# Transformer stack with several attention layers, low-rank and expert layers

A Trainium2 kernel in raw Bass, and a series of changes to it. Each change is traced through the code, then its result is given.

The kernel carries eight blocks of 128 tokens in `x` through six add-and-normalise stages: two opening attention layers, a routed low-rank layer, two attention stages looped over eight groups, and a routed expert layer. The sync engine streams weight chunks through the five slots of `raw`; the scalar engine and a subtracting engine split each chunk into a high and a low part, and `mm3` multiplies the parts in three matmuls. The tensor engine writes into the eight banks of `ps`, which the scalar and vector engines evacuate, while gpsimd works on SBUF tiles only. Everything is ordered by explicit semaphores that count upward through the whole kernel, with tables such as `NORMS`, `TURNS` and `ADDS` giving each stage its starting count.

## The inputs

The reference program's inputs, by name, type and shape:

~~~text
x: float32 [8, 128, 512]
ctx_4096: float32 [8, 128, 512]
L0_attn_Wqkv: float32 [512, 384]
L0_attn_bqkv: float32 [384]
L0_attn_Wo: float32 [128, 512]
L0_attn_bo: float32 [512]
L0_ffn_W: float32 [512, 512]
L0_ffn_b: float32 [512]
L0_ffn_A: float32 [64, 512]
L0_ffn_B: float32 [512, 64]
L0_ffn_gate_w: float32 [4, 512]
L0_ffn_gate_b: float32 [4]
L1_attn_wq: float32 [512, 4096]
L1_attn_wk: float32 [512, 1024]
L1_attn_wv: float32 [512, 1024]
L1_attn_wo: float32 [4096, 512]
L1_xattn_Wq: float32 [512, 4096]
L1_xattn_bq: float32 [4096]
L1_xattn_Wkv: float32 [512, 2048]
L1_xattn_bkv: float32 [2048]
L1_xattn_Wo: float32 [4096, 512]
L1_xattn_bo: float32 [512]
L1_ffn_gate_w: float32 [8, 512]
L1_ffn_lora_A: float32 [8, 64, 512]
L1_ffn_lora_B: float32 [8, 512, 64]
~~~

## The kernel

This version passes the check below. Parts that the changes do not touch are left out, as marked.

~~~python
from contextlib import ExitStack
import concourse.bass as bass
from concourse import mybir
F32 = mybir.dt.float32
F32R = mybir.dt.float32r
U32 = mybir.dt.uint32
ALU = mybir.AluOpType
ACT = mybir.ActivationFunctionType
AX = mybir.AxisListType
P = 128
B = 8
D = 512
NC = D // P
TOK = B * P
HALF = TOK // 2
HB = B // 2
HD = 128
GROUPS = 8
REP = 4
TILES = 2 + REP
WT = TILES * D
WO = NC * D
NT, NO = WT // D, WO // D
RING = 5
K_TILE, V_TILE = 0, NT - 1
L0_K, L0_Q, L0_V, L0_RANKS, L0_OUT, L0_B = range(NT)
SLOT_ATTN, SLOT_XATTN, SLOT_MOE = 1, 1 + GROUPS, 1 + 2 * GROUPS
SLOTS = SLOT_MOE + 1
XH, XD = 8, 16
LR, NE0 = 64, 4
NE = 8
SCALE = float(HD) ** -0.5
EPS = 1e-5
NEG = -1e30
C_ID, C_COS, C_SIN, C_CAUSAL, C_BLOCK, C_GROUP, C_SEG, C_IOTA, C_POW = 0, 128, 256, 384, 512, 640, 648, 712, 720
CONSTS = 728
R_BO0, R_B1, R_BO5, R_GATE = 0, D, 2 * D, 3 * D
ROWS = 3 * D + 8
def build(nc, x_in, ctx_in, w_tile, w_out, biases, consts, rows, out):
    with ExitStack() as stack:
        def sb(name, shape, dt=F32):
            return stack.enter_context(nc.sbuf_tensor(name, shape, dt))
        def sem(name):
            return stack.enter_context(nc.semaphore(name))
# ... lines 45 to 52 left out
        KT = sb("KT", [P, TOK])
        VT = sb("VT", [P, 2, HALF])
# ... lines 55 to 79 left out
        ps = stack.enter_context(nc.psum_tensor("ps", [P, 8, D], F32))
# ... lines 81 to 87 left out
        def four(ap):
            return ap.rearrange("p (a b) -> p a b", a=4)
# ... lines 90 to 102 left out
        NORMS = [B * k for k in range(6)]
        HALVES = [2 * k for k in range(6)]
        TURNS = {0: 0, 2: B, 3: 2 * B, 4: 3 * B, 5: 4 * B}
        ADDS = {0: 0, 1: B, 2: 2 * B, 5: 3 * B}
        BIASES = {0: 0, 2: B, 4: 2 * B}
        out_done = sem("out_done")
        def load_tile_chunk(sp, s, k):
            sp.dma_start(raw[:, (k + NO) % RING, :], w_tile[bass.ds(s, 1), k].rearrange("a p n -> p (a n)"))\
                .then_inc(raw_in[(k + NO) % RING], 16)
        def load_out_chunk(sp, s, k):
            sp.dma_start(raw[:, k, :], w_out[bass.ds(s, 1), k].rearrange("a p n -> p (a n)")).then_inc(raw_in[k], 16)
        def load_out_part(sp, s):
            for k in range(NO):
                sp.wait_ge(t_lo, s * NT + k + 2)
                load_out_chunk(sp, s, k)
        def load_next_tile_part(sp, s):
            for k in range(NT):
                if k == 0:
                    sp.wait_ge(t_lo, s * NT + NT)
                elif k < NT - 1:
                    sp.wait_ge(o_lo, s * NO + k)
                else:
                    sp.wait_ge(t_lo, s * NT + NT + 1)
                load_tile_chunk(sp, s + 1, k)
        def split_tile_hi(act, s, k, used=None):
            p = (k + NO) % RING
            act.wait_ge(raw_in[p], s * 32 + (32 if k == NT - 1 else 16))
            if used is not None:
                act.wait_ge(*used)
            act.activation(wth[:, k * D:(k + 1) * D], raw[:, p, :], ACT.Copy).then_inc(t_hi, 1)
        def split_tile_lo(pool, s, k):
            c = slice(k * D, (k + 1) * D)
            pool.wait_ge(t_hi, s * NT + k + 1)
            pool.tensor_tensor(wtl[:, c], raw[:, (k + NO) % RING, :], wth[:, c].bitcast(F32), ALU.subtract)\
                .then_inc(t_lo, 1)
        def split_out_hi(act, s, k):
            act.wait_ge(raw_in[k], s * 32 + 32)
            if k == 0 and not (isinstance(s, int) and s == 0):
                act.wait_ge(o_used, s)
            act.activation(woh[:, k * D:(k + 1) * D], raw[:, k, :], ACT.Copy).then_inc(o_hi, 1)
        def split_out_lo(eng, s, k):
            c = slice(k * D, (k + 1) * D)
            eng.wait_ge(o_hi, s * NO + k + 1)
            eng.tensor_tensor(wol[:, c], raw[:, k, :], woh[:, c].bitcast(F32), ALU.subtract).then_inc(o_lo, 1)
        def mm3(pe, o, wh, wl, xh, xl, first, last, before=None):
            mm = pe.matmul(o, wl, xh, start=first, stop=False)
            if before is not None:
                mm.then_inc(before, 1)
            pe.matmul(o, wh, xl, start=False, stop=False)
            return pe.matmul(o, wh, xh, start=False, stop=last)
        def wt_tile(w, c, t):
            return w[:, t * D + c * P:t * D + (c + 1) * P]
# ... lines 155 to 160 left out
        def turn_bank(k, b):
            return (pS if k in (attn.k, xattn.k) and b >= HB else pA)[b % 2]
        def turn_pe(pe, k, b):
            if k == 0:
                pe.wait_ge(x_loaded[b], 16)
            else:
                pe.wait_ge(normed, NORMS[k - 1] + b + 1)
            if b >= 2:
                pe.wait_ge(xt_lo, TURNS[k] + b - 1)
            for c in range(NC):
                t = pe.transpose(turn_bank(k, b)[:, c * P:(c + 1) * P], x[:, b, c * P:(c + 1) * P], ident)
            t.then_inc(xt_turned, 1)
        def turn_act(act, k, b):
            act.wait_ge(xt_turned, TURNS[k] + b + 1)
            act.activation(xTh[:, :, b * P:(b + 1) * P], four(turn_bank(k, b)), ACT.Copy).then_inc(xt_hi, 1)
        def turn_dve(dve, k, b):
            dve.wait_ge(xt_hi, TURNS[k] + b + 1)
            dve.tensor_tensor(xTl[:, :, b * P:(b + 1) * P], four(turn_bank(k, b)),
                              xTh[:, :, b * P:(b + 1) * P].bitcast(F32), ALU.subtract).then_inc(xt_lo, 1)
        def residual_bias(pool, k, b, loads):
            if b == 0:
                pool.wait_ge(row_in, 16 * loads)
            pool.wait_ge(xt_turned, TURNS[k] + b + 1)
            pool.tensor_tensor(x[:, b, :], x[:, b, :], row[:, 0:D], ALU.add).then_inc(res_ready, 1)
        def norm_stats(dve, k, b, summed=None):
            if summed is None:
                dve.wait_ge(added, ADDS[k] + b + 1)
            dve.bn_stats(stats[:, b, :], x[:, b, :]).then_inc(stat_ready, 1)
            dve.wait_ge(stat_ready, NORMS[k] + b + 1)
            dve.bn_aggr(mv[:, b, :], stats[:, b, :]).then_inc(mv_ready, 1)
            if b % HB == HB - 1:
                h = slice(b - HB + 1, b + 1)
                dve.wait_ge(mv_ready, NORMS[k] + b + 1)
                if k < 2:
                    dve.tensor_scalar(shift[:, h], mv[:, h, 0], -1.0, None, ALU.mult)
                dve.tensor_scalar(vare[:, h], mv[:, h, 1], EPS, None, ALU.add).then_inc(var_ready, 1)
        def norm_pow(pool, k, half):
            h = slice(half * HB, (half + 1) * HB)
            pool.wait_ge(var_ready, HALVES[k] + half + 1)
            pool.tensor_tensor(rstd[:, h], vare[:, h], cst[:, C_POW:C_POW + HB], ALU.pow).then_inc(rstd_ready, 1)
        def norm_shift(pool, k, half):
            h = slice(half * HB, (half + 1) * HB)
            pool.wait_ge(rstd_ready, HALVES[k] + half + 1)
            pool.tensor_tensor(shift[:, h], shift[:, h], rstd[:, h], ALU.mult).then_inc(shift_ready, 1)
        def norm_apply_act(act, k, half):
            act.wait_ge(shift_ready, HALVES[k] + half + 1)
            for b in range(half * HB, (half + 1) * HB):
                act.activation(x[:, b, :], x[:, b, :], ACT.Identity, bias=shift[:, b:b + 1], scale=rstd[:, b:b + 1])\
                    .then_inc(normed, 1)
        def norm_apply(dve, k, half):
            dve.wait_ge(rstd_ready, HALVES[k] + half + 1)
            for b in range(half * HB, (half + 1) * HB):
                dve.tensor_scalar(x[:, b, :], x[:, b, :], mv[:, b, 0:1], rstd[:, b:b + 1], ALU.subtract, ALU.mult)\
                    .then_inc(normed, 1)
        class Softmax:
            def __init__(self, name):
                self.scores = sem(name + "_scores")
                self.masked = sem(name + "_masked") if name == "ga" else None
                self.max = sem(name + "_max")
                self.bias = sem(name + "_bias")
                self.exp = sem(name + "_exp")
                self.recip = sem(name + "_recip")
                self.prob = sem(name + "_prob")
        def soft_max(dve, sf, u, n, mask, s_free=None):
            dve.wait_ge(sf.scores, u + 1)
            src = four(pS[n])
            if mask:
                dve.tensor_tensor(four(sm[:, n, :]), src, causal, ALU.add).then_inc(sf.masked, 1)
                dve.wait_ge(sf.masked, u + 1)
                src = four(sm[:, n, :])
            dve.tensor_reduce(nmax[:, n, :], src, AX.X, ALU.max, negate=True).then_inc(sf.max, 1)
            dve.wait_ge(sf.max, u + 1)
            dve.tensor_scalar(nbias[:, n, :], nmax[:, n, :], SCALE, None, ALU.mult).then_inc(sf.bias, 1)
        def soft_exp(act, sf, u, n, mask):
            act.wait_ge(sf.bias, u + 1)
            for h in range(4):
                src = (sm[:, n, :] if mask else pS[n])[:, h * P:(h + 1) * P]
                a = act.activation(prob[:, n, h * P:(h + 1) * P], src, ACT.Exp, bias=nbias[:, n, h:h + 1],
                                   scale=SCALE, accum_out=esum[:, n, h:h + 1])
            a.then_inc(sf.exp, 1)
        def soft_recip(dve, sf, u, n):
            dve.wait_ge(sf.exp, u + 1)
            dve.reciprocal(rsum[:, n, :], esum[:, n, :]).then_inc(sf.recip, 1)
        def soft_norm(pool, sf, u, n):
            pool.wait_ge(sf.recip, u + 1)
            pool.tensor_tensor(four(prob[:, n, :]), four(prob[:, n, :]),
                               rsum[:, n, :].unsqueeze(2).to_broadcast([P, 4, P]), ALU.mult).then_inc(sf.prob, 1)
        l0 = Softmax("l0")
        a_ready, a_free = sem("l0_tile_ready"), sem("l0_tile_copied")
        l0_vturned, l0_vcopied = sem("l0_vturned"), sem("l0_vcopied")
        l0_pturned, l0_pcopied = sem("l0_pturned"), sem("l0_pcopied")
        l0_o, l0_ohi, l0_olo, l0_y = sem("l0_o"), sem("l0_ohi"), sem("l0_olo"), sem("l0_y")
        L0_TILES = [(t, half) for half in range(2) for t in (L0_K, L0_Q, L0_V)]
        def l0_bank(j):
            return pY if j < 3 else pA[j % 2]
        def l0_dst(t, half):
            c = slice(half * HALF, (half + 1) * HALF)
            return {L0_K: KT[:, c], L0_V: VT[:, half, :], L0_Q: qT[:, 0, c]}[t]
        x2_exp, x2_num, x2_rden = sem("x2_exp"), sem("x2_num"), sem("x2_rden")
        x2_mul, x2_turned = sem("x2_mul"), sem("x2_turned")
        f_ah, f_acopied, f_aturned, f_hm = (sem("f_" + n) for n in ("ah", "acopied", "aturned", "hm"))
        f_step = sem("f_step")
        f_turned, f_hi, f_lo, f_y = (sem("f_" + n) for n in ("turned", "hi", "lo", "y"))
        e_gate, e_gcopied, e_gturned = sem("e_gate"), sem("e_gcopied"), sem("e_gturned")
        e_up, e_diff, e_exp, e_hw = (sem("e_" + n) for n in ("up", "diff", "exp", "hw"))
        GATE_BANK = [pT[0], pA[0]]
        e_step = sem("e_step")
        e_scale = sem("e_scale")
        e_turned, e_hi, e_lo, e_y = (sem("e_" + n) for n in ("turned", "hi", "lo", "y"))
# ... lines 270 to 275 left out
        def narrow_turn(pe, bank, half, n):
            for j in range(HB):
                t = pe.transpose(bank[:, j * P:j * P + n], prob[0:n, half, j * P:(j + 1) * P], ident[0:n, 0:n])
            return t
        def narrow_copy(act, bank, half, n):
            return act.activation(prob[0:n, half, :], bank[0:n, :], ACT.Copy)
        def cast4(ap, n):
            return ap.unsqueeze(2).to_broadcast([P, HB, n])
        def of_all(c, n):
            return cst[:, c:c + n].unsqueeze(1).to_broadcast([P, HB, n])
        def halves_of(bufs, half, rows=P):
            return bufs[2 * half][0:rows, :], bufs[2 * half + 1][0:rows, :]
        down_bufs = [PTh, PTl, OTh, OTl]
        def e_gates(pe, half):
            pe.wait_ge(xt_lo, TURNS[5] + (half + 1) * HB)
            if half == 0:
                pe.wait_ge(t_lo, SLOTS * NT)
            narrow_product(pe, GATE_BANK[half], half, NC * D, NE).then_inc(e_gate, 1)
        def e_gates_turn(pe, half):
            pe.wait_ge(e_gcopied, half + 1)
            narrow_turn(pe, GATE_BANK[half], half, NE).then_inc(e_gturned, 1)
        def e_gates_copy(act, half):
            act.wait_ge(e_gate, half + 1)
            narrow_copy(act, GATE_BANK[half], half, NE).then_inc(e_gcopied, 1)
        def e_hidden(pe, b):
# ... lines 301 to 304 left out
            for c in range(NC):
                w = slice(c * D, (c + 1) * D)
                mm = mm3(pe, pS[b % 2], xTh[:, c, xc], xTl[:, c, xc], wth[:, w], wtl[:, w], c == 0, c == NC - 1,
                         o_used if b == 1 and c == 0 else None)
            mm.then_inc(e_up, 1)
        def e_exps(act, half):
            act.wait_ge(e_diff, half + 1)
            act.activation(logit[:, :, :], logit[:, :, :], ACT.Exp).then_inc(e_exp, 1)
        def e_choose(dve, half):
            s0 = 14 * half
            lg = logit[:, :, :]
            bank = GATE_BANK[half].rearrange("p (j n) -> p j n", j=HB)[:, :, 0:NE]
            def first_best(n, src, one_hot, top, index):
                dve.tensor_reduce(top, src, AX.X, ALU.max).then_inc(e_step, 1)
                dve.wait_ge(e_step, n + 1)
                dve.tensor_tensor(below[:, :, :], src, cast4(top, NE), ALU.is_lt).then_inc(e_step, 1)
                dve.wait_ge(e_step, n + 2)
                dve.scalar_tensor_tensor(below[:, :, :], below[:, :, :], float(NE), of_all(C_IOTA, NE),
                                         ALU.mult, ALU.add).then_inc(e_step, 1)
                dve.wait_ge(e_step, n + 3)
                dve.tensor_reduce(index, below[:, :, :], AX.X, ALU.min).then_inc(e_step, 1)
                dve.wait_ge(e_step, n + 4)
                dve.tensor_tensor(one_hot, of_all(C_IOTA, NE), cast4(index, NE), ALU.is_equal).then_inc(e_step, 1)
                dve.wait_ge(e_step, n + 5)
            dve.wait_ge(e_gturned, half + 1)
            dve.tensor_reduce(best[:, 0, :], bank, AX.X, ALU.max, negate=True).then_inc(e_step, 1)
            dve.wait_ge(e_step, s0 + 1)
            dve.tensor_tensor(lg, bank, cast4(best[:, 0, :], NE), ALU.add).then_inc(e_diff, 1)
            dve.wait_ge(e_exp, half + 1)
            first_best(s0 + 1, lg, first[:, :, :], best[:, 1, :], best[:, 2, :])
            dve.scalar_tensor_tensor(second[:, :, :], first[:, :, :], -4.0, lg, ALU.mult, ALU.add)\
                .then_inc(e_step, 1)
            dve.wait_ge(e_step, s0 + 7)
            first_best(s0 + 7, second[:, :, :], second[:, :, :], best[:, 3, :], best[:, 4, :])
            dve.tensor_tensor(best[:, 5, :], best[:, 1, :], best[:, 3, :], ALU.add).then_inc(e_step, 1)
            dve.tensor_tensor(first[:, :, :], first[:, :, :], second[:, :, :], ALU.add).then_inc(e_step, 1)
            dve.wait_ge(e_step, s0 + 14)
            dve.reciprocal(best[:, 5, :], best[:, 5, :]).then_inc(e_scale, 1)
            dve.tensor_tensor(lg, lg, first[:, :, :], ALU.mult).then_inc(e_scale, 1)
            dve.wait_ge(e_scale, 3 * half + 2)
            dve.tensor_tensor(weight[:, half, :, :], lg, cast4(best[:, 5, :], NE), ALU.mult).then_inc(e_scale, 1)
# ... lines 346 to 360 left out
        TILES_OF = 2 * NT
        TURNS_AFTER = {3: (4, 5), 4: (6, 7)}
        NR = TILES_OF - 2
        NU = 2 + B
        STEP_TILES = [[0, 1, 2], [3, 4], [5], [6], [7], [8], [9], [10, 11]]
        def use(b):
            return b + 1 if b < 5 else b + 2
        V1_USE = 6
        def rope_index(j):
            return NR // 2 + j - (j > 5)
        def tile_dst(t, half):
            c = slice(half * HALF, (half + 1) * HALF)
            return KT[:, c] if t == K_TILE else VT[:, half, :] if t == V_TILE else qT[:, t - 1, c]
# ... lines 374 to 387 left out
        def pe_first(pe, g, tiles):
            for k in tiles:
                pe_first_tile(pe, g, k)
# ... lines 391 to 417 left out
            def turn_p(b):
                pe.wait_ge(sf.prob, i * B + b + 1)
                turn(use(b), prob[:, b % 2, :])
# ... lines 421 to 511 left out
            def split_high(n, o):
                act.wait_ge(g.turned, i * NU + n + 1)
                act.activation(o, four(pT[n % 2]), ACT.Copy).then_inc(g.t_hi, 1)
            def split_v(half):
                split_high(V1_USE if half else 0, Vh[:, half * HB:(half + 1) * HB, :])
# ... lines 517 to 527 left out
            def next_tile(k):
                split_tile_hi(act, i + (g.slot + 1), k, (g.tile_ready, i * TILES_OF + (NT + k + 1)))
            def out_chunks(ks):
                for k in ks:
                    split_out_hi(act, i + g.slot, k)
# ... lines 533 to 589 left out
            def split_low(n, o, hi):
                dve.wait_ge(g.t_hi, i * NU + n + 1)
                dve.tensor_tensor(o, four(pT[n % 2]), hi.bitcast(F32), ALU.subtract).then_inc(g.t_lo, 1)
            def split_v(half):
                h = slice(half * HB, (half + 1) * HB)
                split_low(V1_USE if half else 0, Vl[:, h, :], Vh[:, h, :])
            def split_p(b):
                split_low(use(b), four(PTl[:, :]), four(PTh[:, :]))
            def out_low(b):
                dve.wait_ge(g.o_hi, i * B + b + 1)
                dve.tensor_tensor(OTl[:, :], pO, OTh[:, :].bitcast(F32), ALU.subtract).then_inc(g.o_lo, 1)
# ... lines 601 to 619 left out
            def recip(b):
                dve.wait_ge(sf.exp, i * B + b + 1)
                dve.reciprocal(rsum[:, b % 2, :], esum[:, b % 2, :]).then_inc(sf.recip, 1)
            def out_chunks(ks):
                for k in ks:
                    split_out_lo(dve, i + g.slot, k)
            def turns(bs):
                for b in bs:
                    turn_dve(dve, nxt[0], b)
# ... lines 629 to 665 left out
        def pool_rope(pool, g, t, half, r, value):
            pool.wait_ge(g.rope_m, value)
            pool.tensor_tensor(tile_dst(t, half), m1[:, r % 2, :], m2[:, r % 2, :], ALU.add).then_inc(g.tile_done, 1)
        def pool_first(pool, g, tiles):
            for k in tiles:
                if not g.cross and k != V_TILE:
                    pool_rope(pool, g, k, 0, k, k + 1)
        def g_pool(pool, g, i, last, nxt):
# ... lines 674 to 678 left out
            def norm(b):
                n = b % 2
                pool.wait_ge(sf.recip, i * B + b + 1)
                pool.tensor_tensor(four(prob[:, n, :]), four(prob[:, n, :]),
                                   rsum[:, n, :].unsqueeze(2).to_broadcast([P, 4, P]), ALU.mult).then_inc(sf.prob, 1)
            norm(0)
            rope(0)
# ... lines 686 to 699 left out
                norm_pow(pool, g.k, 1)
        def grouped(eng, one, g, nxt):
            with eng.Fori(0, GROUPS - 1) as i:
                one(eng, g, i, False, None)
            one(eng, g, GROUPS - 1, True, nxt)
        ctx_raw = qT[:, :, :].rearrange("p h t -> p (h t)").rearrange("p (b d) -> p b d", b=B)
        block = stack.enter_context(nc.Block())
        @block.sync
        def _(sp):
            sp.dma_start(cst[:, :], consts).then_inc(const_in, 16)
            for b in range(B):
                sp.dma_start(ctx_raw[:, b, :], ctx_in[b]).then_inc(ctx_loaded[b], 16)
                sp.dma_start(x[:, b, :], x_in[b]).then_inc(x_loaded[b], 16)
                if b < NT - 1:
                    load_tile_chunk(sp, 0, b)
                if b == 2:
                    sp.dma_start(tbias[:, :], biases).then_inc(bias_in, 16)
            sp.wait_ge(t_lo, 1)
            load_tile_chunk(sp, 0, NT - 1)
            sp.dma_start(row[:, 0:D], rows[R_BO0:R_BO0 + D].partition_broadcast(P)).then_inc(row_in, 16)
            sp.dma_start(row[:, D:D + NE], rows[R_GATE:R_GATE + NE].partition_broadcast(P)).then_inc(row_in, 16)
            with sp.Fori(0, SLOTS - 1) as s:
                load_out_part(sp, s)
                load_next_tile_part(sp, s)
            load_out_part(sp, SLOTS - 1)
            for b in range(B):
                sp.wait_ge(normed, NORMS[5] + b + 1)
                sp.dma_start(out[b], x[:, b, :]).then_inc(out_done, 16)
            sp.wait_ge(out_done, 16 * B)
        @block.tensor
        def _(pe):
            pe.wait_ge(const_in, 16)
            def ctx_turn(b):
                pe.wait_ge(c_exp, b + 1)
                if b >= 2:
                    pe.wait_ge(c_keys, b - 1)
                    pe.wait_ge(c_low, b - 1)
                for c in range(NC):
                    cc = slice(c * P, (c + 1) * P)
                    pe.transpose(pT[b % 2][:, cc], prob[:, b % 2, cc], ident)
                    t = pe.transpose(pS[b % 2][:, cc], ctx_raw[:, b, cc], ident)
                t.then_inc(c_turned, 1)
            def ctx_kv(b):
                pe.wait_ge(c_keys, b + 1)
                pe.wait_ge(c_copied, b + 1)
                if b:
                    pe.wait_ge(c_kvm, b)
                for c in range(NC):
                    cc = slice(c * P, (c + 1) * P)
                    mm = pe.matmul(pO[:, 0:P], sm[:, b % 2, cc], m1[:, b % 2, cc], start=(c == 0), stop=(c == NC - 1))
                mm.then_inc(c_kv, 1)
            def l0_tile(j):
                t, half = L0_TILES[j]
                pe.wait_ge(t_lo, t + 1)
                pe.wait_ge(xt_lo, TURNS[0] + HB * (half + 1) if j < 3 else B)
                if j in (1, 2) or j >= 5:
                    pe.wait_ge(a_free, j if j < 5 else j - 1)
                tile_product(pe, l0_bank(j), t, half, xTh, xTl).then_inc(a_ready, 1)
            def l0_scores(half):
                pe.wait_ge(a_free, 3 * half + 2)
                if half == 0:
                    pe.wait_ge(c_kvm, B)
                for j in range(HB):
                    b = half * HB + j
                    mm = pe.matmul(pS[half][:, j * P:(j + 1) * P], qT[:, 0, b * P:(b + 1) * P],
                                   KT[:, b * P:(b + 1) * P], start=True, stop=True)
                mm.then_inc(l0.scores, 1)
            def l0_vturn(half):
                pe.wait_ge(a_free, half * 3 + 3)
# ... lines 769 to 771 left out
            def l0_pturn(half):
                pe.wait_ge(l0.prob, half + 1)
                pe.wait_ge(l0_vcopied, half + 1)
                for j in range(HB):
                    t = pe.transpose(pT[half][:, j * P:(j + 1) * P], prob[:, half, j * P:(j + 1) * P], ident)
                t.then_inc(l0_pturned, 1)
            def l0_values(half):
# ... lines 779 to 781 left out
                for j in range(HB):
                    c = slice(j * P, (j + 1) * P)
                    mm = pe.matmul(pO[:, c], m1[:, half, c], sm[:, half, c], start=True, stop=True)
                mm.then_inc(l0_o, 1)
            def l0_project(half, j):
                b = half * HB + j
# ... lines 788 to 791 left out
                    pe.wait_ge(a_free, 2 * 3)
                if b >= 2:
                    pe.wait_ge(added, ADDS[0] + b - 1)
                mm3(pe, pA[b % 2], OTh[:, c], OTl[:, c], wth[:, w], wtl[:, w], True, True).then_inc(l0_y, 1)
            for b in range(B):
                turn_pe(pe, 0, b)
                ctx_turn(b)
                if b:
                    ctx_kv(b - 1)
                if b >= 5:
                    l0_tile(b - 5)
            ctx_kv(B - 1)
            l0_tile(3)
            l0_scores(0)
            l0_vturn(0)
            l0_tile(4)
            l0_pturn(0)
            l0_tile(5)
            l0_values(0)
            l0_scores(1)
# ... lines 812 to 814 left out
            l0_project(0, 2)
            l0_pturn(1)
            l0_project(0, 3)
            l0_values(1)
            for j in range(HB):
                l0_project(1, j)
            def x2_product(b):
                pe.wait_ge(x2_exp, b + 1)
                if b >= 2:
                    pe.wait_ge(x2_mul, 2 * (b - 1))
                pair = 2 + 2 * (b % 2)
                for c in range(NC):
                    o = ps[:, pair + c // 2, (c % 2) * (P + XH):(c % 2 + 1) * (P + XH)]
                    mm = pe.matmul(o, prob[:, b % 2, c * P:(c + 1) * P], kvm[:, b, :], start=True, stop=True)
                mm.then_inc(x2_num, 1)
            def x2_turn(b):
                pe.wait_ge(x2_mul, 2 * (b + 1))
                if b >= 2:
                    pe.wait_ge(added, ADDS[1] + b - 1)
                for c in range(NC):
                    t = pe.transpose(ps[:, 6 + b % 2, c * P:(c + 1) * P], m2[:, b % 2, c * P:(c + 1) * P], ident)
                t.then_inc(x2_turned, 1)
            for b in range(B):
                x2_product(b)
                if b == B - 1:
                    turn_pe(pe, 2, 0)
                    turn_pe(pe, 2, 1)
                if b:
                    x2_turn(b - 1)
            turn_pe(pe, 2, 2)
            turn_pe(pe, 2, 3)
            x2_turn(B - 1)
            UP = [pS[0], pS[1], pO, pY]
            pe.wait_ge(t_lo, NT)
            pe.wait_ge(o_lo, NO)
            def f_ranks(half):
                pe.wait_ge(xt_lo, TURNS[2] + (half + 1) * HB)
                narrow_product(pe, pT[half], half, L0_RANKS * D, LR + NE0).then_inc(f_ah, 1)
            def f_ranks_turn(half):
                pe.wait_ge(f_acopied, half + 1)
                narrow_turn(pe, pT[half], half, LR + NE0).then_inc(f_aturned, 1)
# ... lines 856 to 868 left out
            def f_down(b):
                pe.wait_ge(f_lo, b // HB + 1)
                c, w = slice((b % HB) * P, (b % HB + 1) * P), slice(L0_B * D, (L0_B + 1) * D)
                th, tl = halves_of(down_bufs, b // HB, LR)
                mm3(pe, UP[b % 4], th[:, c], tl[:, c], wth[0:LR, w], wtl[0:LR, w], False, True).then_inc(f_y, 1)
            f_ranks(0)
            f_up(0)
# ... lines 876 to 902 left out
            def e_down(b):
# ... lines 904 to 907 left out
                for c in range(NC):
                    cc, w = slice(c * P, (c + 1) * P), slice(c * D, (c + 1) * D)
                    mm = mm3(pe, ps[:, 6 + b % 2, :], th[:, cc], tl[:, cc], woh[:, w], wol[:, w], c == 0, c == NC - 1)
                mm.then_inc(e_y, 1)
            e_hidden(pe, 0)
            e_gates_turn(pe, 0)
# ... lines 914 to 920 left out
            for b in range(B):
# ... lines 922 to 929 left out
                if b == 0:
                    pe.wait_ge(o_lo, SLOTS * NO)
                e_down(b)
        @block.scalar
        def _(act):
            def ctx_exp(b):
# ... lines 936 to 938 left out
                act.activation(prob[:, b % 2, :], ctx_raw[:, b, :], ACT.Exp, bias=cmax[:, b:b + 1],
                               accum_out=csum[:, b:b + 1]).then_inc(c_exp, 1)
            def l0_evacuate(j):
                t, half = L0_TILES[j]
                act.wait_ge(a_ready, j + 1)
                act.activation(l0_dst(t, half), l0_bank(j), ACT.Identity, bias=tbias[:, t:t + 1]).then_inc(a_free, 1)
            def l0_vcopy(half):
                act.wait_ge(l0_vturned, half + 1)
                act.activation(m1[:, half, :], pT[half], ACT.Copy).then_inc(l0_vcopied, 1)
            def l0_pcopy(half):
                act.wait_ge(l0_pturned, half + 1)
                act.activation(sm[:, half, :], pT[half], ACT.Copy).then_inc(l0_pcopied, 1)
            def l0_out(half):
                act.wait_ge(l0_o, half + 1)
                if half:
                    act.wait_ge(l0_y, HB)
                act.activation(OTh[:, :], pO, ACT.Copy).then_inc(l0_ohi, 1)
            ctx_exp(0)
            for b in range(B):
                turn_act(act, 0, b)
                if b < B - 1:
                    ctx_exp(b + 1)
                act.wait_ge(c_turned, b + 1)
                act.activation(cTh[:, :, b * P:(b + 1) * P], four(pS[b % 2]), ACT.Copy).then_inc(c_act, 1)
                if b >= 2:
                    act.wait_ge(c_kv, b - 1)
                act.activation(sm[:, b % 2, :], pT[b % 2], ACT.Copy).then_inc(c_keys, 1)
                if b < NT - 1:
                    split_tile_hi(act, 0, b)
                if b == 5:
                    act.wait_ge(bias_in, 16)
                if b >= 5:
                    l0_evacuate(b - 5)
            l0_evacuate(3)
            soft_exp(act, l0, 0, 0, False)
            l0_vcopy(0)
            l0_evacuate(4)
            l0_pcopy(0)
            l0_evacuate(5)
            l0_out(0)
            soft_exp(act, l0, 1, 1, False)
            l0_vcopy(1)
            split_tile_hi(act, 0, NT - 1)
            split_out_hi(act, 0, 0)
            l0_pcopy(1)
            l0_out(1)
            act.wait_ge(res_ready, BIASES[0] + B)
            act.dma_start(row[:, 0:D], rows[R_B1:R_B1 + D].partition_broadcast(P)).then_inc(row_in, 16)
            norm_apply_act(act, 0, 0)
            for b in range(B):
                if b == HB:
                    norm_apply_act(act, 0, 1)
                act.wait_ge(normed, NORMS[0] + b + 1)
                if b >= 2:
                    act.wait_ge(x2_num, b - 1)
                act.activation(prob[:, b % 2, :], x[:, b, :], ACT.Exp).then_inc(x2_exp, 1)
                if 1 <= b < NO:
                    split_out_hi(act, 0, b)
                elif HB <= b < HB + L0_RANKS:
                    split_tile_hi(act, SLOT_ATTN, b - HB, (l0_y, B))
            norm_apply_act(act, 1, 0)
            def f_ranks_copy(half):
                act.wait_ge(f_ah, half + 1)
                narrow_copy(act, pT[half], half, LR + NE0).then_inc(f_acopied, 1)
            for b in range(HB):
                turn_act(act, 2, b)
            norm_apply_act(act, 1, 1)
            f_ranks_copy(0)
            for b in range(HB, B):
                turn_act(act, 2, b)
            def f_split(half):
                act.wait_ge(f_turned, half + 1)
                act.activation(halves_of(down_bufs, half, LR)[0], pT[half][0:LR, :], ACT.Copy).then_inc(f_hi, 1)
            f_split(0)
            f_ranks_copy(1)
# ... lines 1014 to 1028 left out
            for b in range(B):
# ... lines 1030 to 1032 left out
                act.wait_ge(e_turned, b + 1)
                act.activation(halves_of(down_bufs, b % 2)[0], pT[b % 2], ACT.Copy).then_inc(e_hi, 1)
                if b == 1:
                    e_gates_copy(act, 1)
# ... lines 1037 to 1039 left out
        def _(dve):
            dve.wait_ge(const_in, 16)
            for b in range(B):
                op = dve.tensor_copy(kvm[:, b, P:P + XH], cst[:, C_GROUP:C_GROUP + XH])
            op.then_inc(c_set, 1)
            def ctx_max(b):
                dve.wait_ge(ctx_loaded[b], 16)
                dve.tensor_reduce(cmax[:, b:b + 1], ctx_raw[:, b, :], AX.X, ALU.max, negate=True).then_inc(c_max, 1)
            def ctx_kvm(b):
                dve.wait_ge(c_exp, b + 1)
                dve.reciprocal(crs[:, b:b + 1], csum[:, b:b + 1]).then_inc(c_rs, 1)
                dve.wait_ge(c_rs, b + 1)
                dve.wait_ge(c_kv, b + 1)
                dve.scalar_tensor_tensor(kvm[:, b, 0:P], pO[:, 0:P], crs[:, b:b + 1], cst[:, C_BLOCK:C_BLOCK + P],
                                         ALU.mult, ALU.mult).then_inc(c_kvm, 1)
            def l0_out_low(half):
                dve.wait_ge(l0_ohi, half + 1)
                dve.tensor_tensor(OTl[:, :], pO, OTh[:, :].bitcast(F32), ALU.subtract).then_inc(l0_olo, 1)
            def l0_add(b):
                dve.wait_ge(l0_y, b + 1)
                dve.wait_ge(res_ready, BIASES[0] + b + 1)
                dve.tensor_tensor(x[:, b, :], pA[b % 2], x[:, b, :], ALU.add).then_inc(added, 1)
                norm_stats(dve, 0, b)
            ctx_max(0)
            ctx_max(1)
            for b in range(B):
                if b < B - 2:
                    ctx_max(b + 2)
                turn_dve(dve, 0, b)
                dve.wait_ge(c_act, b + 1)
                dve.tensor_tensor(cTl[:, :, b * P:(b + 1) * P], four(pS[b % 2]),
                                  cTh[:, :, b * P:(b + 1) * P].bitcast(F32), ALU.subtract).then_inc(c_low, 1)
                if b:
                    ctx_kvm(b - 1)
            ctx_kvm(B - 1)
            soft_max(dve, l0, 0, 0, False)
            soft_recip(dve, l0, 0, 0)
            l0_out_low(0)
            soft_max(dve, l0, 1, 1, False)
            l0_add(0)
            soft_recip(dve, l0, 1, 1)
            for b in range(1, HB):
                l0_add(b)
            l0_out_low(1)
            for b in range(HB, B):
                l0_add(b)
            def x2_divide(b):
                pair = 2 + 2 * (b % 2)
                dve.wait_ge(x2_num, b + 1)
                both = ps[:, pair:pair + 2, 0:2 * (P + XH)].rearrange("p k (c w) -> p k c w", c=2)
                dve.reciprocal(rden[:, b % 2, :, :].rearrange("p (k c) g -> p k c g", k=2), both[:, :, :, P:P + XH])\
                    .then_inc(x2_rden, 1)
                dve.wait_ge(x2_rden, b + 1)
                if b >= 2:
                    dve.wait_ge(x2_turned, b - 1)
                for k in range(2):
                    o = m2[:, b % 2, 2 * k * P:2 * (k + 1) * P].rearrange("p (c g e) -> p c g e", c=2, g=XH)
                    i0 = both[:, k, :, 0:P].rearrange("p c (g e) -> p c g e", g=XH)
                    r = rden[:, b % 2, 2 * k:2 * k + 2, :].unsqueeze(3).to_broadcast([P, 2, XH, XD])
                    dve.tensor_tensor(o, i0, r, ALU.mult).then_inc(x2_mul, 1)
            x2_divide(0)
            for b in range(B):
                if b < B - 1:
                    x2_divide(b + 1)
                if b >= B - 2:
                    for c in (0, 1) if b == B - 2 else (2, 3):
                        turn_dve(dve, 2, c)
                dve.wait_ge(x2_turned, b + 1)
                dve.tensor_tensor(x[:, b, :], ps[:, 6 + b % 2, :], x[:, b, :], ALU.add).then_inc(added, 1)
                norm_stats(dve, 1, b)
            dve.wait_ge(row_in, 32)
            def f_choose(half):
                s0 = 6 * half
# ... lines 1113 to 1123 left out
                dve.wait_ge(f_step, s0 + 3)
                dve.scalar_tensor_tensor(bl, bl, float(NE), of_all(C_IOTA, NE0), ALU.mult, ALU.add).then_inc(f_step, 1)
                dve.wait_ge(f_step, s0 + 4)
                dve.tensor_reduce(index, bl, AX.X, ALU.min).then_inc(f_step, 1)
# ... lines 1128 to 1130 left out
                dve.tensor_tensor(m1[:, half, 0:HB * LR].rearrange("p (j r) -> p j r", j=HB), keep[:, :, :],
                                  four_seqs[:, :, 0:LR], ALU.mult).then_inc(f_hm, 1)
            f_choose(0)
            for b in range(HB, B):
# ... lines 1135 to 1161 left out
            def e_weigh(b):
# ... lines 1163 to 1167 left out
                dve.tensor_tensor(m1[:, b % 2, :].rearrange("p (e r) -> p e r", e=NE),
                                  pS[b % 2].rearrange("p (e r) -> p e r", e=NE),
                                  weight[:, b // HB, b % HB, :].unsqueeze(2).to_broadcast([P, NE, D // NE]),
                                  ALU.mult).then_inc(e_hw, 1)
            def e_split(b):
                dve.wait_ge(e_hi, b + 1)
# ... lines 1174 to 1183 left out
            for b in range(B):
                if b < B - 2:
                    e_weigh(b + 2)
                if b < B - 1:
                    e_split(b + 1)
                dve.wait_ge(e_y, b + 1)
                dve.tensor_tensor(x[:, b, :], ps[:, 6 + b % 2, :], x[:, b, :], ALU.add).then_inc(added, 1)
                norm_stats(dve, 5, b)
                if b == 1:
                    e_choose(dve, 1)
                if b == B - 2:
                    norm_apply(dve, 5, 0)
            norm_apply(dve, 5, 1)
        @block.gpsimd
        def _(pool):
            pool.wait_ge(const_in, 16)
            for b in range(B):
                bc = slice(b * P, (b + 1) * P)
                pool.wait_ge(c_low, b + 1)
                if b >= 2:
                    pool.wait_ge(c_kv, b - 1)
                pool.tensor_tensor(four(m1[:, b % 2, :]), cTh[:, :, bc].bitcast(F32), cTl[:, :, bc].bitcast(F32), ALU.add)\
                    .then_inc(c_copied, 1)
                if b < NT - 1:
                    split_tile_lo(pool, 0, b)
            for b in range(HB):
                residual_bias(pool, 0, b, 2)
            soft_norm(pool, l0, 0, 0)
            for b in range(HB, B):
                residual_bias(pool, 0, b, 2)
            soft_norm(pool, l0, 1, 1)
            split_tile_lo(pool, 0, NT - 1)
            split_out_lo(pool, 0, 0)
            norm_pow(pool, 0, 0)
            norm_shift(pool, 0, 0)
            for k in range(1, NO):
                split_out_lo(pool, 0, k)
            norm_pow(pool, 0, 1)
            norm_shift(pool, 0, 1)
            for k in range(L0_RANKS):
                split_tile_lo(pool, SLOT_ATTN, k)
            norm_pow(pool, 1, 0)
            norm_shift(pool, 1, 0)
            norm_pow(pool, 1, 1)
            norm_shift(pool, 1, 1)
            for b in range(B):
                residual_bias(pool, 2, b, 3)
            for k in range(L0_RANKS, NT - 1):
                split_tile_lo(pool, SLOT_ATTN, k)
            norm_pow(pool, 2, 0)
            norm_pow(pool, 2, 1)
            split_tile_lo(pool, SLOT_ATTN, NT - 1)
            pool_first(pool, attn, range(NT))
            grouped(pool, g_pool, attn, (xattn.k, xattn))
            for b in range(B):
                residual_bias(pool, xattn.k, b, 4)
            grouped(pool, g_pool, xattn, (5, None))
            for k in range(NO):
                split_out_lo(pool, SLOT_MOE, k)
            norm_pow(pool, 5, 0)
            norm_pow(pool, 5, 1)
def constants():
    import numpy as np
    c = np.zeros((P, CONSTS), np.float32)
    c[:, C_ID:C_ID + P] = np.eye(P)
    inv = 1.0 / 500000.0 ** (np.arange(0, HD, 2, dtype=np.float64) / HD)
    wavelen = 2.0 * np.pi / inv
    smooth = (1024 / wavelen - 1.0) / (4.0 - 1.0)
    scaled = np.where(wavelen > 1024 / 1.0, inv / 8.0, inv)
    mid = (wavelen <= 1024 / 1.0) & (wavelen >= 1024 / 4.0)
    scaled = np.where(mid, (1 - smooth) * inv / 8.0 + smooth * inv, scaled).astype(np.float32)
    emb = np.arange(P, dtype=np.float32)[:, None] * scaled[None, :]
    cos, sin = np.cos(emb).T, np.sin(emb).T
    c[:, C_COS:C_COS + P] = np.concatenate([cos, cos])
    c[:, C_SIN:C_SIN + P] = np.concatenate([sin, -sin])
    c[:, C_CAUSAL:C_CAUSAL + P] = np.where(np.tril(np.ones((P, P))) > 0, 0.0, NEG)
    head = np.arange(P) // XD
    c[:, C_BLOCK:C_BLOCK + P] = head[:, None] == head[None, :]
    c[:, C_GROUP:C_GROUP + XH] = head[:, None] == np.arange(XH)[None, :]
    c[:, C_SEG:C_SEG + LR] = np.searchsorted([8, 16, 32, 64], np.arange(LR), side="right")
    c[:, C_IOTA:C_IOTA + NE] = np.arange(NE)
    c[:, C_POW:C_POW + 8] = -0.5
    return c
def chunks(w):
    return w.reshape(-1, P, w.shape[1]).transpose(1, 0, 2)
# ... lines 1269 to 1273 left out
    def tile(s, t, w):
        wt[s, t] = chunks(w).reshape(P, D)
    def columns(w, n):
        return w[:, n * P:(n + 1) * P]
# ... lines 1278 to 1313 left out
def kernel(**inputs):
# ... lines 1315 to 1319 left out
    aps = [nc.dram_tensor(n, a.shape, F32, kind="ExternalInput").ap() for n, a in arrays.items()]
    out = nc.dram_tensor("out", [B, P, D], F32, kind="ExternalOutput").ap()
# ... lines 1322 to 1325 left out
~~~

## The check

Each version is built for the chip and then run in the instruction-level simulator with its race detector on. The run must end, and the outputs must be finite and agree with the reference within bounds. A version can fail by a data race (a PSUM bank conflict among them), a semaphore race, a deadlock, NaN or inf, wrong values, a read of memory that it has not written, or a refusal by the build. The simulator fills memory that was never written with NaN and refuses most reads of bytes that still belong to an earlier tile.

## Change 1, to the kernel above

This one passes the check and is taken as given; a later change starts from it.

~~~diff
--- before.py
+++ after.py
@@ -257,7 +257,12 @@
             c = slice(half * HALF, (half + 1) * HALF)
             return {L0_K: KT[:, c], L0_V: VT[:, half, :], L0_Q: qT[:, 0, c]}[t]
         x2_exp, x2_num, x2_rden = sem("x2_exp"), sem("x2_num"), sem("x2_rden")
-        x2_mul, x2_turned = sem("x2_mul"), sem("x2_turned")
+        x2_copied, x2_mul, x2_turned = sem("x2_copied"), sem("x2_mul"), sem("x2_turned")
+        def x2_banks(b):
+            pair = 2 + 2 * (b % 2)
+            return ps[:, pair:pair + 2, 0:2 * (P + XH)].rearrange("p k (c w) -> p k c w", c=2)
+        def by_chunk(buf, b):
+            return buf[:, b % 2].rearrange("p (k c) w -> p k c w", k=2)
         f_ah, f_acopied, f_aturned, f_hm = (sem("f_" + n) for n in ("ah", "acopied", "aturned", "hm"))
         f_step = sem("f_step")
         f_turned, f_hi, f_lo, f_y = (sem("f_" + n) for n in ("turned", "hi", "lo", "y"))
~~~

## Change 2, on top of change 1

~~~diff
--- before.py
+++ after.py
@@ -826,26 +826,27 @@
             def x2_product(b):
                 pe.wait_ge(x2_exp, b + 1)
                 if b >= 2:
-                    pe.wait_ge(x2_mul, 2 * (b - 1))
-                pair = 2 + 2 * (b % 2)
+                    pe.wait_ge(x2_copied, b - 1)
+                    pe.wait_ge(x2_rden, b - 1)
                 for c in range(NC):
-                    o = ps[:, pair + c // 2, (c % 2) * (P + XH):(c % 2 + 1) * (P + XH)]
-                    mm = pe.matmul(o, prob[:, b % 2, c * P:(c + 1) * P], kvm[:, b, :], start=True, stop=True)
+                    mm = pe.matmul(x2_banks(b)[:, c // 2, c % 2, :], prob[:, b % 2, c * P:(c + 1) * P], kvm[:, b, :], start=True, stop=True)
                 mm.then_inc(x2_num, 1)
             def x2_turn(b):
-                pe.wait_ge(x2_mul, 2 * (b + 1))
+                pe.wait_ge(x2_mul, b + 1)
                 if b >= 2:
                     pe.wait_ge(added, ADDS[1] + b - 1)
                 for c in range(NC):
                     t = pe.transpose(ps[:, 6 + b % 2, c * P:(c + 1) * P], m2[:, b % 2, c * P:(c + 1) * P], ident)
                 t.then_inc(x2_turned, 1)
-            for b in range(B):
-                x2_product(b)
-                if b == B - 1:
+            x2_product(0)
+            x2_product(1)
+            for b in range(B - 1):
+                if b < B - 2:
+                    x2_product(b + 2)
+                if b == B - 2:
                     turn_pe(pe, 2, 0)
                     turn_pe(pe, 2, 1)
-                if b:
-                    x2_turn(b - 1)
+                x2_turn(b)
             turn_pe(pe, 2, 2)
             turn_pe(pe, 2, 3)
             x2_turn(B - 1)
@@ -989,19 +990,30 @@
             l0_out(1)
             act.wait_ge(res_ready, BIASES[0] + B)
             act.dma_start(row[:, 0:D], rows[R_B1:R_B1 + D].partition_broadcast(P)).then_inc(row_in, 16)
-            norm_apply_act(act, 0, 0)
-            for b in range(B):
-                if b == HB:
-                    norm_apply_act(act, 0, 1)
+            def x2_exps(b):
                 act.wait_ge(normed, NORMS[0] + b + 1)
                 if b >= 2:
                     act.wait_ge(x2_num, b - 1)
                 act.activation(prob[:, b % 2, :], x[:, b, :], ACT.Exp).then_inc(x2_exp, 1)
-                if 1 <= b < NO:
-                    split_out_hi(act, 0, b)
-                elif HB <= b < HB + L0_RANKS:
-                    split_tile_hi(act, SLOT_ATTN, b - HB, (l0_y, B))
-            norm_apply_act(act, 1, 0)
+            norm_apply_act(act, 0, 0)
+            x2_exps(0)
+            x2_exps(1)
+            for b in range(B):
+                if b == 2:
+                    norm_apply_act(act, 0, 1)
+                if b < B - 2:
+                    x2_exps(b + 2)
+                act.wait_ge(x2_num, b + 1)
+                if b >= 2:
+                    act.wait_ge(x2_mul, b - 1)
+                act.activation(m1[:, b % 2, :].rearrange("p (k c w) -> p k c w", k=2, c=2), x2_banks(b)[:, :, :, 0:P],
+                               ACT.Copy).then_inc(x2_copied, 1)
+                if b < NO - 1:
+                    split_out_hi(act, 0, b + 1)
+                elif b < NO - 1 + L0_RANKS:
+                    split_tile_hi(act, SLOT_ATTN, b - (NO - 1), (l0_y, B))
+                if b == 6:
+                    norm_apply_act(act, 1, 0)
             def f_ranks_copy(half):
                 act.wait_ge(f_ah, half + 1)
                 narrow_copy(act, pT[half], half, LR + NE0).then_inc(f_acopied, 1)
@@ -1088,24 +1100,16 @@
             l0_out_low(1)
             for b in range(HB, B):
                 l0_add(b)
-            def x2_divide(b):
-                pair = 2 + 2 * (b % 2)
-                dve.wait_ge(x2_num, b + 1)
-                both = ps[:, pair:pair + 2, 0:2 * (P + XH)].rearrange("p k (c w) -> p k c w", c=2)
-                dve.reciprocal(rden[:, b % 2, :, :].rearrange("p (k c) g -> p k c g", k=2), both[:, :, :, P:P + XH])\
-                    .then_inc(x2_rden, 1)
-                dve.wait_ge(x2_rden, b + 1)
-                if b >= 2:
-                    dve.wait_ge(x2_turned, b - 1)
-                for k in range(2):
-                    o = m2[:, b % 2, 2 * k * P:2 * (k + 1) * P].rearrange("p (c g e) -> p c g e", c=2, g=XH)
-                    i0 = both[:, k, :, 0:P].rearrange("p c (g e) -> p c g e", g=XH)
-                    r = rden[:, b % 2, 2 * k:2 * k + 2, :].unsqueeze(3).to_broadcast([P, 2, XH, XD])
-                    dve.tensor_tensor(o, i0, r, ALU.mult).then_inc(x2_mul, 1)
-            x2_divide(0)
-            for b in range(B):
-                if b < B - 1:
-                    x2_divide(b + 1)
+            def x2_recip(b):
+                dve.wait_ge(x2_copied, b + 1)
+                if b >= 2:
+                    dve.wait_ge(x2_mul, b - 1)
+                dve.reciprocal(by_chunk(rden, b), x2_banks(b)[:, :, :, P:P + XH]).then_inc(x2_rden, 1)
+            x2_recip(0)
+            x2_recip(1)
+            for b in range(B):
+                if b < B - 2:
+                    x2_recip(b + 2)
                 if b >= B - 2:
                     for c in (0, 1) if b == B - 2 else (2, 3):
                         turn_dve(dve, 2, c)
@@ -1221,14 +1225,26 @@
             split_out_lo(pool, 0, 0)
             norm_pow(pool, 0, 0)
             norm_shift(pool, 0, 0)
-            for k in range(1, NO):
-                split_out_lo(pool, 0, k)
+            def x2_weigh(b):
+                pool.wait_ge(x2_copied, b + 1)
+                pool.wait_ge(x2_rden, b + 1)
+                if b >= 2:
+                    pool.wait_ge(x2_turned, b - 1)
+                pool.tensor_tensor(m2[:, b % 2, :].rearrange("p (g e) -> p g e", e=XD),
+                                   m1[:, b % 2, :].rearrange("p (g e) -> p g e", e=XD),
+                                   rden[:, b % 2].rearrange("p c g -> p (c g)").unsqueeze(2).to_broadcast([P, NC * XH, XD]),
+                                   ALU.mult).then_inc(x2_mul, 1)
             norm_pow(pool, 0, 1)
             norm_shift(pool, 0, 1)
+            for b in range(B):
+                x2_weigh(b)
+                if b < NO - 1:
+                    split_out_lo(pool, 0, b + 1)
+                if b == HB:
+                    norm_pow(pool, 1, 0)
+                    norm_shift(pool, 1, 0)
             for k in range(L0_RANKS):
                 split_tile_lo(pool, SLOT_ATTN, k)
-            norm_pow(pool, 1, 0)
-            norm_shift(pool, 1, 0)
             norm_pow(pool, 1, 1)
             norm_shift(pool, 1, 1)
             for b in range(B):
~~~

The change splits the x2 divide into a scalar copy to `m1`, a vector reciprocal to `rden` and a gpsimd multiply to `m2`, and issues products two blocks ahead. Two things are to be checked: whether `x2_product` rewrites a bank pair only after the copy and `x2_recip` have read it, and whether the waits among the four engines form no cycle in the new program orders.

Even blocks use banks 2 and 3, odd blocks 4 and 5. The scalar copy waits for `x2_num` at `b + 1`, and `x2_recip(b)` waits for `x2_copied` at `b + 1`, so the write and the two reads of a pair follow one another. `x2_product(b)` waits for `x2_copied` and `x2_rden` at `b - 1`, which are both readers of block `b - 2`. Reuse of `m1` and `rden` waits for `x2_mul` at `b - 1`, and reuse of `m2` for `x2_turned` at `b - 1`.

The vector block issues `x2_recip(b + 2)` before the add of block `b`. It needs `x2_mul` at `b + 1`, which is `x2_weigh(b)`, and the copy of `b + 2`, hence `x2_product(b + 2)`. That product stands ahead of `x2_turn(b)` and behind `x2_turn(b - 1)`, whose `added` wait reaches only the add of block `b - 3`.

The scalar engine's `norm_apply_act(act, 1, 0)` at `b == 6` needs `shift_ready` 3, which gpsimd gives after `x2_weigh(4)` and the add of block 3. That add follows `x2_recip(5)`, which needs copy 5 and `x2_mul` 4; both precede the two waits. Before the add of block 6 the vector engine waits in `turn_dve` for turns queued ahead of `x2_turn(6)` and for `turn_act` halves that follow copy 7, which needs `x2_num` 8 and `x2_mul` 6; none of these needs that add. Gpsimd's `split_out_lo` for chunk `b + 1` waits for the `split_out_hi` that follows copy `b`, on which `x2_weigh(b)` already rests. No circle forms.

Verdict: it passes the check.

Result: the version passed the check.

## Change 3, to the kernel above

~~~diff
--- before.py
+++ after.py
@@ -188,16 +188,18 @@
             dve.bn_stats(stats[:, b, :], x[:, b, :]).then_inc(stat_ready, 1)
             dve.wait_ge(stat_ready, NORMS[k] + b + 1)
             dve.bn_aggr(mv[:, b, :], stats[:, b, :]).then_inc(mv_ready, 1)
-            if b % HB == HB - 1:
-                h = slice(b - HB + 1, b + 1)
+            if b % HB == HB - 1 or (k == 5 and b == B - 2):
+                h = slice(b, b + 1) if k == 5 and b == B - 1 else slice(b // HB * HB, b + 1)
                 dve.wait_ge(mv_ready, NORMS[k] + b + 1)
                 if k < 2:
                     dve.tensor_scalar(shift[:, h], mv[:, h, 0], -1.0, None, ALU.mult)
                 dve.tensor_scalar(vare[:, h], mv[:, h, 1], EPS, None, ALU.add).then_inc(var_ready, 1)
         def norm_pow(pool, k, half):
             h = slice(half * HB, (half + 1) * HB)
+            if k == 5 and half:
+                h = slice(HB, B - 1) if half == 1 else slice(B - 1, B)
             pool.wait_ge(var_ready, HALVES[k] + half + 1)
-            pool.tensor_tensor(rstd[:, h], vare[:, h], cst[:, C_POW:C_POW + HB], ALU.pow).then_inc(rstd_ready, 1)
+            pool.tensor_tensor(rstd[:, h], vare[:, h], cst[:, C_POW:C_POW + h.stop - h.start], ALU.pow).then_inc(rstd_ready, 1)
         def norm_shift(pool, k, half):
             h = slice(half * HB, (half + 1) * HB)
             pool.wait_ge(rstd_ready, HALVES[k] + half + 1)
@@ -209,7 +211,10 @@
                     .then_inc(normed, 1)
         def norm_apply(dve, k, half):
             dve.wait_ge(rstd_ready, HALVES[k] + half + 1)
-            for b in range(half * HB, (half + 1) * HB):
+            bs = range(half * HB, (half + 1) * HB)
+            if k == 5 and half:
+                bs = range(HB, B - 1) if half == 1 else [B - 1]
+            for b in bs:
                 dve.tensor_scalar(x[:, b, :], x[:, b, :], mv[:, b, 0:1], rstd[:, b:b + 1], ALU.subtract, ALU.mult)\
                     .then_inc(normed, 1)
         class Softmax:
@@ -706,10 +711,14 @@
         block = stack.enter_context(nc.Block())
         @block.sync
         def _(sp):
-            sp.dma_start(cst[:, :], consts).then_inc(const_in, 16)
-            for b in range(B):
-                sp.dma_start(ctx_raw[:, b, :], ctx_in[b]).then_inc(ctx_loaded[b], 16)
+            sp.dma_start(ctx_raw[:, 0, :], ctx_in[0]).then_inc(ctx_loaded[0], 16)
+            sp.dma_start(cst[:, C_ID:C_ID + P], consts[:, C_ID:C_ID + P]).then_inc(const_in, 16)
+            for b in range(B):
+                if b:
+                    sp.dma_start(ctx_raw[:, b, :], ctx_in[b]).then_inc(ctx_loaded[b], 16)
                 sp.dma_start(x[:, b, :], x_in[b]).then_inc(x_loaded[b], 16)
+                if b == 0:
+                    sp.dma_start(cst[:, C_COS:CONSTS], consts[:, C_COS:CONSTS]).then_inc(const_in, 16)
                 if b < NT - 1:
                     load_tile_chunk(sp, 0, b)
                 if b == 2:
@@ -798,8 +807,8 @@
                 ctx_turn(b)
                 if b:
                     ctx_kv(b - 1)
-                if b >= 5:
-                    l0_tile(b - 5)
+                if HB <= b < HB + 3:
+                    l0_tile(b - HB)
             ctx_kv(B - 1)
             l0_tile(3)
             l0_scores(0)
@@ -965,10 +974,10 @@
                 act.activation(sm[:, b % 2, :], pT[b % 2], ACT.Copy).then_inc(c_keys, 1)
                 if b < NT - 1:
                     split_tile_hi(act, 0, b)
-                if b == 5:
+                if b == HB:
                     act.wait_ge(bias_in, 16)
-                if b >= 5:
-                    l0_evacuate(b - 5)
+                if HB <= b < HB + 3:
+                    l0_evacuate(b - HB)
             l0_evacuate(3)
             soft_exp(act, l0, 0, 0, False)
             l0_vcopy(0)
@@ -1062,6 +1071,10 @@
                 norm_stats(dve, 0, b)
             ctx_max(0)
             ctx_max(1)
+            dve.wait_ge(const_in, 32)
+            for b in range(B):
+                op = dve.tensor_copy(kvm[:, b, P:P + XH], cst[:, C_GROUP:C_GROUP + XH])
+            op.then_inc(c_set, 1)
             for b in range(B):
                 if b < B - 2:
                     ctx_max(b + 2)
@@ -1191,12 +1204,13 @@
                 norm_stats(dve, 5, b)
                 if b == 1:
                     e_choose(dve, 1)
-                if b == B - 2:
+                if b == B - 3:
                     norm_apply(dve, 5, 0)
             norm_apply(dve, 5, 1)
+            norm_apply(dve, 5, 2)
         @block.gpsimd
         def _(pool):
-            pool.wait_ge(const_in, 16)
+            pool.wait_ge(const_in, 32)
             for b in range(B):
                 bc = slice(b * P, (b + 1) * P)
                 pool.wait_ge(c_low, b + 1)
@@ -1242,6 +1256,7 @@
                 split_out_lo(pool, SLOT_MOE, k)
             norm_pow(pool, 5, 0)
             norm_pow(pool, 5, 1)
+            norm_pow(pool, 5, 2)
 def constants():
     import numpy as np
     c = np.zeros((P, CONSTS), np.float32)
~~~

The change loads `cst` in two DMAs, starts `l0_tile` one block earlier, adds a `kvm` copy loop, and splits the last norm's second half in two. Two things are to be checked: whether `norm_stats`, `norm_pow` and `norm_apply` agree on slices and on the counts of `var_ready` and `rstd_ready`, and whether every read of `cst` is ordered after the DMA that fills its columns.

For norm 5, `norm_stats` fires at `b` 3, 6 and 7 with slices 0:4, 4:7 and 7:8. `HALVES[5]` is 10, so `var_ready` goes to 11, 12 and 13. `norm_pow` with `half` 0, 1, 2 waits for those values on the same slices, reading 4, 3 and 1 columns at `C_POW`. `norm_apply` follows `rstd_ready` at 11, 12 and 13 over blocks 0 to 3, 4 to 6, and 7. This place agrees.

`const_in` now counts two DMAs: 16 for columns 0:128 and 16 for `C_COS:CONSTS`, columns 128:728. Gpsimd and the added copy loop wait for 32. The vector block still opens with `dve.wait_ge(const_in, 16)` and its first loop of `tensor_copy` from `cst[:, C_GROUP:C_GROUP + XH]`, columns 640:648.

Those columns belong to the second DMA, issued after the `x` load of block 0. Sixteen increments can come from the first DMA alone, so the copy reads bytes of `cst` that nothing has written. On a chip the later loop would rewrite these `kvm` columns before `x2_product` reads them; the check refuses the read itself.

Verdict: it reads memory that it has not written, or goes out of bounds.

Result: the version read memory that it had not written, or went out of bounds.

~~~text
RuntimeError: Attempt to read data for sbuf tensor cst (id: 31) accessed memory that's uninitialized
~~~

## Change 4, on top of change 2

~~~diff
--- before.py
+++ after.py
@@ -838,15 +838,13 @@
                 for c in range(NC):
                     t = pe.transpose(ps[:, 6 + b % 2, c * P:(c + 1) * P], m2[:, b % 2, c * P:(c + 1) * P], ident)
                 t.then_inc(x2_turned, 1)
-            x2_product(0)
-            x2_product(1)
-            for b in range(B - 1):
-                if b < B - 2:
-                    x2_product(b + 2)
-                if b == B - 2:
+            for b in range(B):
+                x2_product(b)
+                if b == B - 1:
                     turn_pe(pe, 2, 0)
                     turn_pe(pe, 2, 1)
-                x2_turn(b)
+                if b:
+                    x2_turn(b - 1)
             turn_pe(pe, 2, 2)
             turn_pe(pe, 2, 3)
             x2_turn(B - 1)
~~~

The change reorders the tensor block so that `x2_turn(b - 1)` follows `x2_product(b)`, one product ahead in place of two. Two things are to be checked: whether `x2_recip(b + 2)`, which the vector block issues before the add of block `b`, can finish with `x2_product(b + 2)` behind `x2_turn(b)`, and whether the `turn_pe` calls for norm 2 keep their waits satisfiable and their banks free.

`x2_recip(b + 2)` waits for `x2_copied` at `b + 3`, hence for `x2_product(b + 2)`, now queued right behind `x2_turn(b)`. That turn waits for `x2_mul` at `b + 1` and, from `b` = 2, for `added` at 8 + `b` - 1, the add of block `b - 2`, issued two vector iterations earlier. `x2_mul` at `b + 1` is `x2_weigh(b)`, which needs copy `b`, `x2_recip(b)` and `x2_turn(b - 2)`. None of these needs the add of block `b`, so the reciprocal finishes.

At `b` = 7 the order is `x2_product(7)`, `turn_pe` for blocks 0 and 1, then `x2_turn(6)`. The two turns wait for `normed` 9 and 10, from `norm_apply_act(act, 1, 0)`, which rests on the add of block 3. Below block 4, `turn_bank` returns `pA`; its last readers, the `l0_add` calls, brought `added` to 8, and `x2_turn(2)`, ahead on the queue, waited for 9.

Turns 2 and 3 rewrite `pA` after `xt_lo` 9 and 10, from `turn_dve` calls issued before the add of block 6. Their `turn_act` halves follow copy 7, which needs `x2_num` 8 and `x2_mul` 6, both already reachable.

Verdict: it passes the check.

Result: the version passed the check.
